# A change to a kernel

A Trainium2 kernel in raw Bass. Each change is traced through the code before it is run; then its result is given, and at the end why.

## The inputs

From the reference program:

~~~python
kernel_name = 'mk_gnn_preln_d4_gnn_r16_37f8c3'
~~~

The reference program's inputs, by name, type and shape:

~~~text
x: float32 [3125, 64]
src: int32 [103125]
dst: int32 [103125]
edge_attr_32: float32 [103125, 32]
edge_attr_64: float32 [103125, 64]
edge_weight: float32 [103125]
edge_weight_n2: float32 [103125]
L0_gnn_W: float32 [64, 64]
L0_gnn_b: float32 [64]
L0_gnn_deg_coeff: float32 [2]
L0_gnn_coeff_param: float32 [3]
L0_gnn_scale_param: float32 [1]
L1_gnn_We: float32 [32, 64]
L1_gnn_be: float32 [64]
L1_gnn_W1: float32 [64, 64]
L1_gnn_b1: float32 [64]
L1_gnn_W2: float32 [64, 64]
L1_gnn_b2: float32 [64]
L1_gnn_eps_gin: float32 []
L1_gnn_gamma: float32 [64]
L1_gnn_beta: float32 [64]
L2_gnn_node_ln_w: float32 [64]
L2_gnn_node_ln_b: float32 [64]
L2_gnn_node_W: float32 [32, 64]
L2_gnn_node_b: float32 [32]
L2_gnn_edge_ln_w: float32 [64]
L2_gnn_edge_ln_b: float32 [64]
L2_gnn_edge_W: float32 [32, 64]
L2_gnn_edge_b: float32 [32]
L2_gnn_red_ln_w: float32 [64]
L2_gnn_red_ln_b: float32 [64]
L2_gnn_red_W: float32 [64, 64]
L2_gnn_red_b: float32 [64]
L3_gnn_W_l: float32 [64, 384]
L3_gnn_W_r: float32 [64, 384]
L3_gnn_att: float32 [6, 64]
L3_gnn_bias: float32 [64]
~~~

## The kernel

This version passes the check below. Parts that the changes do not touch are left out, as marked.

~~~python
import numpy as np
from contextlib import ExitStack, contextmanager
import concourse.bass as bass
from concourse import mybir
F32 = mybir.dt.float32
I32 = mybir.dt.int32
F16 = mybir.dt.float16
BF16 = mybir.dt.bfloat16
ALU = mybir.AluOpType
ACT = mybir.ActivationFunctionType
AX = mybir.AxisListType.X
DVE = mybir.EngineType.DVE
SP = mybir.EngineType.SP
P = 128
N = 3125
E = 103125
D = 64
B = 8
ROWS = B * P
BATCHES = -(-E // (2 * ROWS)) * 2
TILES = BATCHES * B
PAIRS = BATCHES // 2
NB = -(-(N + P) // P)
NPAD = NB * P
# ... lines 25 to 30 left out
H = 6
HP = H // 2
HALF = D // 2
WH = D + 1
ZH = D + 2
FAR = -1.0e30
class Ctx:
# ... lines 38 to 41 left out
    def sb(self, name, shape, dtype=F32):
        return self.stack.enter_context(self.nc.sbuf_tensor(self.phase + name, shape, dtype))
    def ps(self, name, shape, dtype=F32):
        return self.stack.enter_context(self.nc.psum_tensor(self.phase + name, shape, dtype))
    def sem(self, name):
        self.used.append(self.nc.alloc_semaphore(self.phase + name))
        return self.used[-1]
    def sems(self, *names):
        return [self.sem(n) for n in names]
# ... lines 51 to 60 left out
class Chain:
    def __init__(self, engine, sem):
        self.engine, self.sem, self.count = engine, sem, 0
    def __call__(self, ins):
        self.count += 1
        ins.then_inc(self.sem, 1)
        self.engine.wait_ge(self.sem, self.count)
# ... lines 68 to 87 left out
def wait_past(engine, sem, value):
    if not isinstance(value, int) or value > 0:
        engine.wait_ge(sem, value)
def over(ap, n):
    return ap.unsqueeze(2).to_broadcast([ap.shape[0], ap.shape[1], n])
def rows_over(ap, n):
    return ap.unsqueeze(1).to_broadcast([ap.shape[0], n, ap.shape[1]])
def tiles3(ap, a=B):
    return ap.rearrange("p (a b) -> p a b", a=a)
def setup(nc, k, ins):
    with Ctx(nc, "setup_") as c:
# ... lines 99 to 128 left out
        with nc.Block() as block:
# ... lines 130 to 158 left out
            def _(dve):
# ... lines 160 to 171 left out
                step(dve.tensor_tensor(k.dst_rel[:, :], dst_f[:, :], zc[:, :], ALU.subtract))
                step(dve.tensor_scalar(k.win_node[:, :], zc[:, :], k.col0[:, :], None, ALU.add))
                step(dve.tensor_tensor(k.ident[:, :], k.row0[:, :],
                                       k.col0[:, :].to_broadcast([P, P]), ALU.is_equal))
                step(dve.tensor_scalar(k.center[:, :], k.ident[0:D, 0:D], -1.0 / D, None, ALU.add))
                step(dve.tensor_tensor(k.stacked[:, :], k.ident[:, 0:D], k.ident[:, D:P], ALU.add))
# ... lines 178 to 199 left out
                step(dve.tensor_scalar(k.eWw[:, :], k.eW[:, :], k.elw[:, :], None, ALU.mult))
                step(dve.tensor_scalar(k.rWw[:, :], k.rW[0:D, :], k.rlw[:, :], None, ALU.mult))
                step(dve.tensor_copy(k.elb_col[:, :], k.elb[:, 0:1].to_broadcast([D, P])))
                step(dve.tensor_copy(k.rlb_col[:, :], k.rlb[:, 0:1].to_broadcast([D, P])))
# ... lines 204 to 211 left out
                step(dve.memset(att[:, :, D], 1.0))
                step(dve.memset(att[:, :, D + 1], -1.0))
# ... lines 214 to 221 stand in the diff
                          start=True, stop=True).then_inc(done, 1)
# ... lines 223 to 232 stand in the diff
    return ap.rearrange("p (q b) -> p b q", b=NB)[:, b, :]
class Norm:
# ... lines 235 to 239 left out
    def dve(self, dve, step, out, in_, tmp, relu=False):
# ... lines 241 to 243 left out
        step(dve.scalar_tensor_tensor(out, over(s[:, 0, :], D), -1.0 / D, in_, ALU.mult, ALU.add))
# ... lines 245 to 248 left out
        if relu:
            step(dve.scalar_tensor_tensor(out, out, 0.0, over(s[:, 3, :], D), ALU.max, ALU.mult))
        else:
            step(dve.tensor_tensor(out, out, over(s[:, 3, :], D), ALU.mult))
# ... lines 253 to 257 left out
def transposed(pe, k, ps, src):
    for b in range(NB):
        last = pe.transpose(ps[0:D, b * P:(b + 1) * P], src[:, b, :], k.ident[:, :])
    return last
def node0(nc, k):
    with Ctx(nc, "node0_") as c:
        step_s, hT_ready, hTs_ready, wh_ready, nsq_ready, nrm_ready, row_ready, stored = c.sems(
# ... lines 265 to 268 left out
        ps = c.ps("node_ps", [P, 4096])
# ... lines 270 to 328 left out
def node2(nc, k):
    with Ctx(nc, "node2_") as c:
# ... lines 331 to 336 left out
        ps = c.ps("node_ps", [P, 4096])
        chunks = [(o, min(512, NPAD - o)) for o in range(0, NPAD, 512)]
        with nc.Block() as block:
# ... lines 340 to 379 left out
            def _(dve):
# ... lines 381 to 408 left out
                dve.scalar_tensor_tensor(k.wh[:, :, 0:HALF], k.wh[:, :, 0:HALF], 0.01,
                                         k.wh[:, :, 0:HALF], ALU.mult, ALU.max).then_inc(hn_ready, 1)
# ... lines 411 to 422 left out
            def _(sp):
                sp.wait_ge(hn_ready, 1)
                sp.dma_start(k.t_hn.rearrange("(p b) d -> p b d", p=P),
                             k.wh[:, :, 0:HALF]).then_inc(stored, 16)
# ... lines 427 to 432 left out
        ps = c.ps("node_ps", [P, 8, 512])
# ... lines 434 to 466 left out
def node4(nc, k, out):
    L = 1.0507009873554805
    A = 1.6732632423543772
    with Ctx(nc, "node4_") as c:
        step_s, one_summed, two_summed, oT_ready, copied, o_ready, m_ready, e_ready, x_ready, stored = c.sems(
            "dve_step", "summed_by_gpsimd", "summed_by_vector", "heads_t_in_psum", "heads_t_ready", "heads_in_psum", "negative_part_ready", "exp_ready", "x_ready", "out_stored")
        ps = c.ps("node_ps", [P, 4096])
        half = NPAD // 1024 * 512
        oT = k.accT2[0:D, 0:NPAD]
        def part(acc, j):
            return acc[:, j * NPAD:(j + 1) * NPAD]
        with nc.Block() as block:
# ... lines 479 to 496 left out
            def _(act):
                act.wait_ge(oT_ready, 1)
                act.activation(oT[:, 0:half], ps[0:D, 0:half], ACT.Copy).then_inc(copied, 1)
# ... lines 500 to 502 left out
            def _(dve):
# ... lines 504 to 508 left out
                dve.tensor_copy(oT[:, half:NPAD], ps[0:D, half:NPAD]).then_inc(copied, 1)
# ... lines 510 to 527 left out
class Gather:
    def __init__(self, c, k, table, slot, free):
        self.k, self.table, self.slot, self.free = k, table, slot, free
        self.idx = [c.sb(f"gather_idx{h}", [P, B], I32) for h in (0, 1)]
        self.gate = c.sem("pool_gate")
        self.idx_loaded = [c.sem(f"idx_loaded{h}") for h in (0, 1)]
        self.gathered = [c.sem(f"gathered{h}") for h in (0, 1)]
    def load(self, sp, t, h):
        wait_past(sp, self.gathered[h], B * 16 * t)
        sp.dma_start(self.idx[h][:, :], self.k.src_t[:, bass.ds(t * 2 * B + h * B, B)]
                     ).then_inc(self.idx_loaded[h], 16)
    def gather(self, nc, pool, t, h, kept=None):
        n = 2 * t + h + 1
        pool.wait_ge(self.idx_loaded[h], 16 * (t + 1))
        pool.wait_ge(self.free, n)
        if kept:
            wait_past(pool, kept[h], 16 * t)
        pool.sem_inc(self.gate, 1)
        for j in range(B):
            nc.gpsimd.indirect_dma_start(
                self.slot(h, j), None, self.table[:, :],
                bass.IndirectOffsetOnAxis(ap=self.idx[h][:, j:j + 1], axis=0)).then_inc(self.gathered[h], 16)
    def loop(self, nc, pool, kept=None):
        def body(t, last):
            self.gather(nc, pool, t, 0, kept)
            self.gather(nc, pool, t, 1, kept)
        pairs(pool, body)
def window_starts(nc, k, engine, t, h):
# ... lines 556 to 564 stand in the diff
    with Ctx(nc, "edge0_") as c:
        idx = [c.sb(f"gather_idx{q}", [P, PB], I32) for q in (0, 1)]
        g = [c.sb(f"src_rows{q}", [P, PB, WH]) for q in (0, 1)]
        win = [c.sb(f"window{q}", [P, PB, D]) for q in (0, 1)]
        drow = [c.sb(f"dst_row{h}", [P, ROWS], I32) for h in (0, 1)]
        oht = [c.sb(f"onehot_t{h}", [P, ROWS]) for h in (0, 1)]
# ... lines 571 to 582 left out
        idx_loaded = [c.sem(f"idx_loaded{q}") for q in (0, 1)]
        gathered = [c.sem(f"gathered{q}") for q in (0, 1)]
        rows_loaded = [c.sem(f"rows_loaded{h}") for h in (0, 1)]
        win_loaded = [c.sem(f"window_loaded{q}") for q in (0, 1)]
        (oht_ready, wc_ready, wc_read, norm_ready, hi_ready, lo_ready, oh_ready, oh_used, all_summed,
# ... lines 588 to 595 left out
        gate = c.sem("pool_gate")
        with nc.Block() as block:
            @block.sync
            def _(sp):
                def body(t, q, m):
                    wait_past(sp, gathered[q], 16 * PB * m)
                    sp.dma_start(idx[q][:, :], k.src_t[:, bass.ds(t * PB, PB)]).then_inc(idx_loaded[q], 16)
                    for h in (0, 1):
                        wait_past(sp, oht_ready, 2 * t + h - 1)
                        sp.dma_start(drow[h][:, :], k.dst_row[bass.ds(2 * t + h, 1), :].to_broadcast([P, ROWS])
# ... lines 606 to 613 left out
            def _(pool):
                nc.gpsimd.memset(k.sums_t[:, NR:NPAD], 0.0)
                def body(t, q, m):
# ... lines 617 to 620 left out
                    for j in range(PB):
                        nc.gpsimd.indirect_dma_start(
                            g[q][:, j, :], None, k.t_wh[:, :],
                            bass.IndirectOffsetOnAxis(ap=idx[q][:, j:j + 1], axis=0)).then_inc(gathered[q], 16)
                by_parity(pool, body)
            @block.tensor
            def _(pe):
                def expand(t, q, m, h):
                    pe.wait_ge(win_loaded[q], 16 * PB * (m + 1))
                    pe.wait_ge(oht_ready, 2 * t + h + 1)
                    wait_past(pe, wc_read, 2 * t + h)
                    for j in range(B):
                        mm = pe.matmul(wc[:, j, :], oht[h][:, j * P:(j + 1) * P], win[q][:, h * B + j, :],
                                       start=True, stop=True)
                    mm.then_inc(wc_ready, 1)
                def add_up(t, q, j):
                    pe.wait_ge(oh_ready, PB * t + j + 1)
                    first = isinstance(t, int) and t == 0 and j == 0
                    for i, (o, w) in enumerate(CHUNKS):
                        mm = pe.matmul(acc[:, i, 0:w], halves[q][:, j, :, :].rearrange("p a d -> p (a d)"),
                                       ring[j % RING][:, o:o + w], start=first, stop=False)
                    mm.then_inc(oh_used, 1)
# ... lines 643 to 655 left out
                for i, (o, w) in enumerate(CHUNKS):
                    mm = pe.matmul(acc[:, i, 0:w], k.nothing[:, :], ring[RING - 1][:, o:o + w],
                                   start=False, stop=True)
                mm.then_inc(all_summed, 1)
            @block.scalar
            def _(act):
# ... lines 662 to 673 left out
                def high(t, q):
                    act.wait_ge(v_done, t + 1)
                    wait_past(act, oh_used, PB * (t - 1))
                    act.activation(halves[q][:, :, 0, :], v[:, :, :], ACT.Copy).then_inc(hi_ready, 1)
# ... lines 678 to 691 left out
                act.activation(k.sums_t[:, 0:1536].rearrange("p (a b) -> p a b", a=3), acc[:, 0:3, :],
                               ACT.Copy).then_inc(copied, 1)
            @block.vector
            def _(dve):
                def spread(t, h):
                    dve.wait_ge(rows_loaded[h], 16 * (t + 1))
                    wait_past(dve, wc_ready, 2 * t + h - 1)
                    dve.tensor_tensor(tiles3(oht[h][:, :]), tiles3(drow[h][:, :]),
                                      over(k.win_node[:, bass.ds(t * PB + h * B, B)], P),
                                      ALU.is_equal).then_inc(oht_ready, 1)
                def one(t, q, j):
                    wait_past(dve, oh_used, PB * t + j + 1 - RING)
                    dve.tensor_scalar(ring[j % RING][:, :], k.node_row[:, :], col[q][:, j:j + 1],
                                      mag[q][:, j:j + 1], ALU.is_equal, ALU.mult).then_inc(oh_ready, 1)
# ... lines 706 to 713 left out
                def both_norms(t, q):
                    dve.tensor_tensor(s[:, 1, :], g[q][:, :, D], nrm[q][:, 1, :], ALU.mult).then_inc(norms_done, 1)
                    wait_past(dve, oh_ready, PB * (t - 1))
                    dve.tensor_copy(col[q][:, :], k.src_f[:, bass.ds(t * PB, PB)]).then_inc(col_done, 1)
# ... lines 718 to 835 left out
def accumulate(nc, dve, k, ps, rows, t, h, n, added):
    for j, base in enumerate(window_starts(nc, k, DVE, t, h)):
        dve.wait_ge(added[j - 2], n if j != 1 else n + 1)
        acc = k.acc[j % 2][0:rows, bass.ds(base, P)]
        dve.tensor_tensor(acc, acc, ps[0:rows, j, :], ALU.add).then_inc(added[j], 1)
def edge1(nc, k):
    with Ctx(nc, "edge1_") as c:
        g = [c.sb(f"src_rows{h}", [P, B, D]) for h in (0, 1)]
        ea = [c.sb(f"edge_attr{h}", [32, ROWS]) for h in (0, 1)]
        oh = [c.sb(f"onehot{h}", [P, B, P]) for h in (0, 1)]
# ... lines 846 to 857 stand in the diff
                def body(t, last):
                    for h in (0, 1):
                        ga.load(sp, t, h)
                        sp.wait_ge(m_ready, 2 * t + h + 1)
                        sp.dma_start(ea[h][:, :], k.ea32[bass.ds(2 * t + h, 1)].rearrange("a f e -> (a f) e")
# ... lines 863 to 865 left out
            def _(pool):
                ga.loop(nc, pool)
            @block.tensor
            def _(pe):
                def messages(n, h, tt):
                    pe.wait_ge(msg_ready, n)
                    pe.wait_ge(ea_ready[h], 16 * tt)
                    pe.wait_ge(ga.gathered[h], B * 16 * tt)
                    pe.matmul(m[h][:, :, :], k.ident[:, :], g[h][:, :, :], start=True, stop=False)
                    for j in range(B):
                        mm = pe.matmul(m[h][:, j, :], ea[h][:, j * P:(j + 1) * P], k.We[:, :],
                                       start=False, stop=(j == B - 1))
                    mm.then_inc(m_ready, 1)
# ... lines 879 to 881 left out
                def body(t, last):
                    for h in (0, 1):
# ... lines 884 to 887 left out
                        pe.wait_ge(oh_ready, n)
                        pe.wait_ge(msg_ready, n + 2)
                        for j in range(B):
                            mm = pe.matmul(sp_[h][:, j, :], msg[h][:, j, :], oh[h][:, j, :],
                                           start=True, stop=True)
                        mm.then_inc(sums_ready, 1)
# ... lines 894 to 905 left out
            def _(dve):
                dve.sem_inc(added[B - 2], 1)
# ... lines 908 to 937 stand in the diff
        (hep_ready, sq1, std1_ready, inv1, he_sc, he_b, cat_ready, catTp_ready, catT_ready, rp_ready,
         sq2, std2_ready, inv2, u_sc, u_b, oh_ready, msg_ready, sums_ready, ones_ready) = c.sems(
            "he_in_psum", "squares1_done", "std1_ready", "inverse1_done", "he_scaled", "he_shifted",
# ... lines 941 to 948 stand in the diff
                def body(t, last):
# ... lines 950 to 956 stand in the diff
            def _(pool):
                ga.loop(nc, pool)
            @block.tensor
# ... lines 960 to 968 stand in the diff
                    pe.wait_ge(oh_ready, n)
                    for j in range(B):
                        mm = pe.matmul(sums[:, j, :], msg[h][:, j, :], oh[h][:, j, :], start=True, stop=True)
                    mm.then_inc(sums_ready, 1)
                pe.sem_inc(catTp_ready, 2)
                edge_part(0, 1)
                pe.wait_ge(ones_ready, 1)
                def body(t, first, last):
                    for h in (0, 1):
# ... lines 978 to 998 stand in the diff
                                pe.wait_ge(added[B - 1], n)
                            sum_up(n - 1, 1 - h)
                ends_apart(pe, body)
                pe.wait_ge(added[B - 1], BATCHES + 1)
                sum_up(BATCHES, 1)
            @block.scalar
            def _(act):
# ... lines 1006 to 1014 left out
                root(hep[:, :, HALF:HALF + D], 0, 1, sq1, std1_ready)
                def body(t, first, last):
# ... lines 1017 to 1023 stand in the diff
                        act.wait_ge(rp_ready, n)
                        root(rp[:, :, D:2 * D], 1, n, sq2, std2_ready)
                ends_apart(act, body)
            @block.vector
# ... lines 1028 to 1035 stand in the diff
                    dve.wait_ge(inv1, n)
# ... lines 1037 to 1047 stand in the diff
                    dve.wait_ge(inv2, n)
# ... lines 1049 to 1055 stand in the diff
                                             ALU.mult, ALU.max).then_inc(msg_ready, 1)
                def add(n, h, t):
                    dve.wait_ge(sums_ready, n)
                    accumulate(nc, dve, k, sums, D + 1, t, h, n, added)
                def body(t, first, last):
                    for h in (0, 1):
# ... lines 1062 to 1074 stand in the diff
def edge3a(nc, k):
    with Ctx(nc, "edge3a_") as c:
        g = [c.sb(f"src_rows{h}", [P, B, D]) for h in (0, 1)]
        win = [c.sb(f"window{h}", [P, B, D]) for h in (0, 1)]
        drow = [c.sb(f"dst_row{h}", [P, ROWS], I32) for h in (0, 1)]
        oht = [c.sb(f"onehot_t{h}", [P, ROWS]) for h in (0, 1)]
        hcT = [c.sb(f"both_ends_t{h}", [P, ROWS]) for h in (0, 1)]
        terms = c.sb("terms", [P, B, H * ZH])
        scs = [c.sb(f"scores{h}", [P, H, B]) for h in (0, 1)]
        scT = [c.sb(f"scores_t{h}", [H * B, P]) for h in (0, 1)]
# ... lines 1085 to 1090 stand in the diff
        stored = [c.sem(f"scores_stored{h}") for h in (0, 1)]
# ... lines 1092 to 1097 stand in the diff
            def _(sp):
                def load(t, h):
                    n = 2 * t + h + 1
                    sp.wait_ge(hcTp_ready, n)
                    sp.wait_ge(oht_ready, n)
                    sp.dma_start(drow[h][:, :], k.dst_row[bass.ds(2 * t + h, 1), :].to_broadcast([P, ROWS])
                                 ).then_inc(rows_ready[h], 16)
                    for j, base in enumerate(window_starts(nc, k, SP, t, h)):
                        sp.dma_start(win[h][:, j, :], k.t_h3[bass.ds(base, P), :]
                                     ).then_inc(win_ready[h], 16)
                ga.load(sp, 0, 0)
                ga.load(sp, 0, 1)
                load(0, 0)
                load(0, 1)
                def body(t, last):
                    for h in (0, 1):
                        sp.wait_ge(ga.gathered[h], B * 16 * (t + 1))
                        if not last:
                            ga.load(sp, t + 1, h)
                        sp.dma_start(k.kept[bass.ds(2 * t + h, 1)].rearrange("a p (b d) -> (a p) b d", b=B),
# ... lines 1118 to 1121 left out
                for h in (0, 1):
                    sp.wait_ge(kept[h], 16 * PAIRS)
            @block.gpsimd
            def _(pool):
                ga.loop(nc, pool, kept)
            @block.tensor
            def _(pe):
# ... lines 1129 to 1131 left out
                def turn(n, h, tt):
                    pe.wait_ge(hcT_ready, n)
                    pe.wait_ge(oht_ready, n + 2)
                    pe.wait_ge(win_ready[h], B * 16 * tt)
                    for j in range(B):
                        cols = slice(j * P, (j + 1) * P)
                        pe.matmul(hcTp[D:P, cols], win[h][:, j, :], oht[h][:, cols], start=True, stop=True)
                    pe.wait_ge(ga.gathered[h], B * 16 * tt)
                    for j in range(B):
                        cols = slice(j * P, (j + 1) * P)
                        mm = pe.matmul(hcTp[0:D, cols], g[h][:, j, :], k.ident[:, :], start=True, stop=True)
                    mm.then_inc(hcTp_ready, 1)
                def project(n, h, q):
                    pe.wait_ge(terms_ready, 4 * (n - 1) + q + 1)
                    for i in (0, 1):
                        j = 2 * q + i
                        mm = pe.matmul(zp[q % 2][:, i, 0:H * ZH], hcT[h][:, j * P:(j + 1) * P],
                                       k.Wz[:, :], start=True, stop=True)
                    mm.then_inc(z_ready, 1)
# ... lines 1151 to 1169 left out
                turn_scores(BATCHES, 1)
            @block.scalar
            def _(act):
                act.sem_inc(hcT_ready, 1)
                act.sem_inc(scT_ready, 1)
                def turned(n, h):
                    act.wait_ge(hcTp_ready, n + 2)
                    act.wait_ge(z_ready, 4 * n)
                    act.activation(hcT[h][:, :], hcTp[:, :], ACT.Copy).then_inc(hcT_ready, 1)
                def store(n, h, at, tt):
                    act.wait_ge(scTp_ready, n + 2)
                    wait_past(act, stored[h], 16 * tt)
                    act.activation(scT[h][:, :], scTp[:, :], ACT.Copy).then_inc(scT_ready, 1)
                    act.wait_ge(scT_ready, n + 1)
                    act.dma_start(k.scores_d[:, bass.ds(at, 1)].rearrange("h a b e -> h (a b) e"),
# ... lines 1185 to 1195 left out
                with act.Fori(2, PAIRS - 1) as t:
                    body(t, False, False)
                body(PAIRS - 1, False, True)
                store(BATCHES, 1, BATCHES - 1, PAIRS - 1)
                for h in (0, 1):
                    act.wait_ge(stored[h], 16 * PAIRS)
            @block.vector
            def _(dve):
# ... lines 1204 to 1214 stand in the diff
                    dve.wait_ge(summed, 2 * n + q // 2 + 1)
                    dve.scalar_tensor_tensor(terms[:, 2 * q:2 * q + 2, :], zp[q % 2][:, :, 0:H * ZH], 0.0,
                                             rows_over(k.att_z[:, :], 2), ALU.max, ALU.mult
                                             ).then_inc(terms_ready, 1)
                def sum_terms(n, h, half):
                    dve.wait_ge(terms_ready, 4 * (n - 1) + 2 * half + 4)
                    dve.wait_ge(scTp_ready, n)
                    j = half * B // 2
# ... lines 1223 to 1234 stand in the diff
                            onehot_t(n + 2, h, t + 1)
                        weigh(n, 2)
# ... lines 1237 to 1239 left out
def softmax(nc, k):
# ... lines 1241 to 1243 left out
    with Ctx(nc, "softmax_") as c:
# ... lines 1245 to 1247 left out
        end = c.sb("ends", [Q, TILES])
# ... lines 1249 to 1260 left out
        ps = c.ps("carry_ps", [P, 512])
        with nc.Block() as block:
# ... lines 1263 to 1302 left out
            def _(dve):
                step = Chain(dve, step_s)
                passes = [0]
                def scan(out, data, flags, op0, op1, nothing, back, heads=H, ready=None):
# ... lines 1307 to 1318 left out
                    dve.tensor_copy(edge[:, 1, 0:heads], carry[:, 0:1].to_broadcast([Q, heads])).then_inc(edge_ready, 1)
# ... lines 1320 to 1329 left out
                step(dve.tensor_tensor(keep[:, :], ids[:, 1:TILES + 1], ids[:, 0:TILES], ALU.is_equal))
# ... lines 1331 to 1334 left out
                step(dve.tensor_tensor(loop[:, 0, :], ids[:, 1:TILES + 1], src[:, :], ALU.is_equal))
                scan(times, loop, keep, ALU.mult, ALU.add, 0.0, False, 1)
                step(dve.tensor_scalar(times[:, :, :], times[:, :, :], 1.0, None, ALU.is_equal))
# ... lines 1338 to 1352 left out
def edge3b(nc, k):
    POOL_T, ACT_T = range(0, 5), range(5, 8)
    with Ctx(nc, "edge3b_") as c:
        raw = [c.sb(f"alpha_t{h}", [H * B, P]) for h in (0, 1)]
        al = [c.sb(f"alpha{h}", [P, H, B]) for h in (0, 1)]
        st = [c.sb(f"src_rows{h}", [P, B, D]) for h in (0, 1)]
        hp = [c.sb(f"weighted{h}", [P, B, H, D]) for h in (0, 1)]
# ... lines 1360 to 1365 stand in the diff
            "alpha_in_psum", "alpha_ready", "weighted_by_gpsimd",
            "weighted_by_scalar", "onehot_ready", "accumulator_zeroed")
        summed = [c.sem(f"sums_in_psum{j}") for j in range(B)]
        added = [c.sem(f"added{j}") for j in range(B)]
        starts = [0, 0, 0, 0, 1, 1, 1, 2]
        def weigh(engine, h, tiles):
            a, b = tiles[0], tiles[-1] + 1
            rows = st[h][:, a:b, :].unsqueeze(2).to_broadcast([P, b - a, H, D])
            weights = al[h][:, :, a:b].rearrange("p h b -> p b h").unsqueeze(3).to_broadcast([P, b - a, H, D])
            return engine.tensor_tensor(hp[h][:, a:b, :, :], rows, weights, ALU.mult)
        with nc.Block() as block:
            @block.sync
            def _(sp):
                def body(t, last):
                    for h in (0, 1):
                        n = 2 * t + h + 1
                        at = bass.ds(2 * t + h, 1)
# ... lines 1383 to 1402 left out
            def _(act):
                act.sem_inc(hp_act, 2)
                def body(t, last):
                    for h in (0, 1):
# ... lines 1407 to 1410 left out
                        for j in ACT_T:
                            for a in range(H):
                                w = act.activation(hp[h][:, j, a, :], st[h][:, j, :], ACT.Copy,
# ... lines 1414 to 1417 left out
            def _(pe):
                pe.sem_inc(alp_ready, 2)
                pe.sem_inc(summed[B - 1], 2)
                def alphas(h, tt):
                    pe.wait_ge(raw_ready[h], 16 * tt)
                    pe.matmul(alp[h][:, :], raw[h][:, :], k.ident[0:H * B, 0:H * B], start=True,
                              stop=True).then_inc(alp_ready, 1)
                alphas(0, 1)
                def body(t, last):
                    for h in (0, 1):
# ... lines 1428 to 1430 left out
                        pe.wait_ge(oh_ready, n)
                        pe.wait_ge(hp_pool, n + 2)
                        for j in range(B):
# ... lines 1434 to 1437 left out
                            for i in range(HP):
                                mm = pe.matmul(sums[j % 4][:, i, :],
                                               hp[h][:, j, 2 * i:2 * i + 2, :].rearrange("p a d -> p (a d)"),
                                               oh[h][:, j, :], start=True, stop=True)
                            mm.then_inc(summed[j], 1)
                pairs(pe, body)
            @block.vector
            def _(dve):
# ... lines 1446 to 1449 left out
                def prepare(n, h, t):
                    dve.wait_ge(alp_ready, n + 2)
# ... lines 1452 to 1458 stand in the diff
                def body(t, last):
                    for h in (0, 1):
# ... lines 1461 to 1463 left out
                        for j, base in enumerate(window_starts(nc, k, DVE, t, h)):
                            dve.wait_ge(summed[j], n + 2 if j == B - 1 else n)
                            dve.wait_ge(added[j - 2], n + starts[j - 2] - (j < 2))
                            acc = acc3[j % 2][:, :, bass.ds(base, P)]
                            dve.tensor_tensor(acc, acc, sums[j % 4][:, :, :], ALU.add).then_inc(added[j], 1)
                pairs(dve, body)
def build(nc, ins, out):
    k = Kept()
    dram = lambda name, shape: nc.dram_tensor(name, shape, F32).ap()
    k.t_wh = dram("table_wh", (NPAD, WH))
    k.t_h = dram("table_h", (NPAD, D))
    k.t_hn = dram("table_hn", (NPAD, HALF))
    k.t_h3 = dram("table_h3", (NPAD, D))
    k.kept = dram("kept_rows", (BATCHES, P, B * D))
    k.scores_d = dram("scores_by_head", (H, BATCHES, B, P))
    k.src_run = ins["src_run"]
    k.src_t, k.dst_row, k.ea32, k.ea64, k.dst_seq = (
        ins["src_t"], ins["dst_row"], ins["ea32"], ins["ea64"], ins["dst_seq"])
    with Ctx(nc) as c:
# ... lines 1483 to 1490 left out
        k.dst_rel = c.sb("dst_rel", [P, TILES])
        k.win_node = c.sb("win_node", [P, TILES])
        k.w_pos = c.sb("w_pos", [P, TILES])
        k.w_neg = c.sb("w_neg", [P, TILES])
        k.ident = c.sb("ident", [P, P])
        k.row0 = c.sb("row0", [P, P])
# ... lines 1497 to 1500 left out
        k.center = c.sb("center", [D, D])
        k.W0 = c.sb("W0", [D + 1, D])
        widths = [2, 3, 1, 1, D, HALF, D, D, D, D, D, D, D, D, H * D]
# ... lines 1504 to 1515 left out
        k.nW = c.sb("nW", [D + 1, HALF])
        k.elw = c.sb("elw", [D, 1])
        k.elb = c.sb("elb", [D, 1])
        k.eW = c.sb("eW", [D, HALF])
# ... lines 1520 to 1522 left out
        k.Wz = c.sb("Wz", [P, H * ZH])
        k.att_z = c.sb("att_z", [P, H * ZH])
# ... lines 1525 to 1532 stand in the diff
        k.rlb_col = c.sb("rlb_col", [D, P])
        with Ctx(nc, "layer0_") as layer:
            k.node_row = layer.sb("node_row", [P, NR], F16)
# ... lines 1536 to 1556 left out
def kernel(x, src, dst, edge_attr_32, edge_attr_64, edge_weight, edge_weight_n2, L0_gnn_W, L0_gnn_b,
# ... lines 1558 to 1564 left out
    def padded(a, rows, fill=0):
        a = np.asarray(a)
        out = np.full((rows,) + a.shape[1:], fill, a.dtype)
        out[:a.shape[0]] = a
# ... lines 1569 to 1574 stand in the diff
    def row(a):
        return np.ascontiguousarray(np.asarray(a).reshape(1, -1))
    def vec(a):
        return np.ascontiguousarray(np.asarray(a).reshape(-1))
    def col(a):
        return np.ascontiguousarray(np.asarray(a).reshape(-1, 1))
    seq = np.full((BATCHES + 1) * ROWS, -2, np.int32)
    seq[0] = -1
    seq[1:1 + BATCHES * ROWS] = padded(dst, TILES * P, N)
    arrays = {
        "x": padded(x, NPAD),
        "src_t": by_tile(src), "dst_t": by_tile(dst, N),
# ... lines 1587 to 1593 stand in the diff
        "nWT": np.asarray(L2_gnn_node_W).T, "nb": row(L2_gnn_node_b),
        "elw": col(L2_gnn_edge_ln_w), "elb": col(L2_gnn_edge_ln_b),
        "eWT": np.asarray(L2_gnn_edge_W).T,
        "rlw": col(L2_gnn_red_ln_w), "rlb": col(L2_gnn_red_ln_b),
        "rWT": np.asarray(L2_gnn_red_W).T, "rb": row(L2_gnn_red_b),
        "Wl": L3_gnn_W_l, "Wr": L3_gnn_W_r,
        "vectors": np.concatenate([vec(v) for v in (
# ... lines 1601 to 1605 left out
    arrays = {f"in_{name}": np.ascontiguousarray(a) for name, a in arrays.items()}
    ins = {name[3:]: nc.dram_tensor(name, a.shape, mybir.dt.from_np(a.dtype), kind="ExternalInput").ap()
# ... lines 1608 to 1611 left out
~~~

## The check

Each version is built for the chip and then run in the instruction-level simulator with its race detector on. The run must end, and the outputs must be finite and agree with the reference within bounds. A version can fail by a data race, a semaphore race, a deadlock, NaN or inf, wrong values, a read of memory that it has not written, or a refusal by the build. The simulator fills memory that was never written with NaN and refuses most reads of bytes that still belong to an earlier tile. The race detector takes semaphore waits and drains, with what follows from them, as order. Queue order serves between TensorE's matmuls and transposes, except in the row-tile case below; on another engine it does not order a compute instruction's write after an earlier compute instruction's read, whatever the distance. It also counts as data races, when nothing orders them, two engines on one PSUM bank and 32-partition quadrant, reads included; two matmuls from different row tiles of one tiling mode into one bank and quadrant; and two Pool instructions in which different Q7 cores both read or both write the same 16 partitions, the cores being counted from each operand's start partition. A wait on an engine's compute instruction covers its earlier compute instructions. Most reads of SBUF or PSUM bytes last written under another tensor's name are refused, padding included.

## Change 1, to the kernel above

~~~diff
--- before.py
+++ after.py
@@ -214,8 +214,9 @@
         with nc.psum_tensor("fold", [P, 512], F32) as fold, nc.Block() as block:
             @block.tensor
             def _(pe):
-                pe.matmul(fold[0:D, 0:HALF], k.center[:, :], k.eWw[:, :], start=True, stop=True)
-                pe.matmul(fold[0:D, 64:64 + D], k.center[:, :], k.rWw[:, :], start=True, stop=True)
+                for o in (0, D):
+                    pe.matmul(fold[o:o + D, 0:HALF], k.center[:, :], k.eWw[:, :], start=True, stop=True)
+                    pe.matmul(fold[o:o + D, 64:64 + D], k.center[:, :], k.rWw[:, :], start=True, stop=True)
                 pe.matmul(fold[:, 128:128 + HALF], k.elb_col[:, :], k.eW[:, :],
                           start=True, stop=True)
                 pe.matmul(fold[:, 192:192 + D], k.rlb_col[:, :], k.rW[0:D, :],
@@ -223,10 +224,12 @@
             @block.vector
             def _(dve):
                 dve.wait_ge(done, 1)
-                dve.tensor_copy(k.eR[:, 0:HALF], fold[0:D, 0:HALF])
-                dve.tensor_copy(k.eR[:, HALF:HALF + D], k.center[:, :])
-                dve.tensor_copy(k.rR[:, 0:D], fold[0:D, 64:64 + D])
-                dve.tensor_copy(k.rR[:, D:2 * D], k.center[:, :])
+                dve.tensor_copy(k.eR[:, 0:HALF], fold[:, 0:HALF])
+                dve.tensor_copy(k.rR[:, 0:D], fold[:, 64:64 + D])
+                for o in (0, D):
+                    own = k.ident[o:o + D, o:o + D]
+                    dve.tensor_scalar(k.eR[o:o + D, HALF:HALF + D], own, -1.0 / D, None, ALU.add)
+                    dve.tensor_scalar(k.rR[o:o + D, D:2 * D], own, -1.0 / D, None, ALU.add)
                 dve.tensor_tensor(k.ec[:, :], fold[:, 128:128 + HALF], k.eb[:, :], ALU.add)
                 dve.tensor_tensor(k.rc[:, :], fold[:, 192:192 + D], k.rb[:, :], ALU.add)
 def block_columns(ap, b):
@@ -556,9 +559,11 @@
     return nc.values_load_multi_w_load_instructions(
         k.dst_i[0:1, bass.ds(t * 2 * B + h * B, B)], [engine], min_val=0, max_val=N,
         skip_runtime_bounds_check_because="dst is a node's number, 0 to N - 1, or N in the padding")[1]
-def onehot(dve, k, out, t, h):
-    return dve.tensor_tensor(out, over(k.dst_rel[:, bass.ds(t * 2 * B + h * B, B)], P),
-                             rows_over(k.row0[:, :], B), ALU.is_equal)
+def onehot(dve, k, out, t, h, row):
+    a = row.shape[1]
+    own = k.dst_rel[:, bass.ds(t * 2 * B + h * B, B)].unsqueeze(2).unsqueeze(3)
+    return dve.tensor_tensor(out.rearrange("p b (a w) -> p b a w", a=a), own.to_broadcast([P, B, a, P // a]),
+                             row.unsqueeze(1).to_broadcast([P, B, a, P // a]), ALU.is_equal)
 def edge0(nc, k):
     RING = 8
     CHUNKS = [(o, min(512, NR - o)) for o in range(0, NR, 512)]
@@ -846,12 +851,14 @@
         msg = [c.sb(f"msg{h}", [P, B, D]) for h in (0, 1)]
         m = [c.ps(f"msg_ps{h}", [P, B, D]) for h in (0, 1)]
         sp_ = [c.ps(f"sums_ps{h}", [D, B, P]) for h in (0, 1)]
+        row = c.ps("columns_ps", [P, 1, P])
         ea_ready = [c.sem(f"edge_attr_loaded{h}") for h in (0, 1)]
         oh_ready, m_ready, msg_ready, sums_ready = c.sems(
             "onehot_ready", "msg_in_psum", "msg_ready", "sums_in_psum")
         ga = Gather(c, k, k.t_h, lambda h, j: g[h][:, j, :], m_ready)
         added = [c.sem(f"added{j}") for j in range(B)]
         cleared = c.sem("accumulators_cleared")
+        row_ready = c.sem("columns_in_psum")
         with nc.Block() as block:
             @block.sync
             def _(sp):
@@ -908,30 +915,32 @@
                 dve.sem_inc(added[B - 1], 2)
                 for acc in k.acc:
                     dve.memset(acc, 0.0).then_inc(cleared, 1)
-                onehot(dve, k, oh[0][:, :, :], 0, 0).then_inc(oh_ready, 1)
+                dve.tensor_copy(row[:, 0, :], k.row0[:, :]).then_inc(row_ready, 1)
+                dve.wait_ge(row_ready, 1)
+                onehot(dve, k, oh[0][:, :, :], 0, 0, row[:, :, :]).then_inc(oh_ready, 1)
                 dve.wait_ge(cleared, 2)
                 def body(t, last):
                     for h in (0, 1):
                         n = 2 * t + h + 1
                         if not (last and h):
-                            onehot(dve, k, oh[1 - h][:, :, :], t + h, 1 - h).then_inc(oh_ready, 1)
+                            onehot(dve, k, oh[1 - h][:, :, :], t + h, 1 - h, row[:, :, :]).then_inc(oh_ready, 1)
                         dve.wait_ge(sums_ready, n + 2)
                         accumulate(nc, dve, k, sp_[h], D, t, h, n, added)
                 pairs(dve, body)
 def edge2(nc, k):
     with Ctx(nc, "edge2_") as c:
-        cat = [c.sb(f"cat{h}", [P, B, D]) for h in (0, 1)]
-        ea = [c.sb(f"edge_attr{h}", [D, ROWS]) for h in (0, 1)]
+        cat = [c.sb(f"cat{h}", [P, B // 2, 2, D]) for h in (0, 1)]
+        ea = [c.sb(f"edge_attr{h}", [P, B // 2, P]) for h in (0, 1)]
         oh = [c.sb(f"onehot{h}", [P, B, P]) for h in (0, 1)]
         msg = [c.sb(f"msg{h}", [P, B, D + 1]) for h in (0, 1)]
-        catT = c.sb("cat_t", [D, ROWS])
+        catT = c.sb("cat_t", [P, B // 2, P])
         junk = c.sb("squares", [P, 2, B, D])
         st = c.sb("stat", [P, 6, B])
         he = c.sb("he_pre", [P, B, HALF])
         he2 = c.sb("he_pre2", [P, B, HALF])
         u, u2 = c.sb("u", [P, B, D]), c.sb("u2", [P, B, D])
         hep = c.ps("he_ps", [P, B, P])
-        catTp = c.ps("cat_t_ps", [D, ROWS])
+        catTp = c.ps("cat_t_ps", [P, B // 2, P])
         rp = c.ps("msg_ps", [P, B, P])
         sums = c.ps("sums_ps", [D + 1, B, P])
         ea_ready = [c.sem(f"edge_attr_loaded{h}") for h in (0, 1)]
@@ -941,8 +950,11 @@
             "cat_ready", "cat_t_in_psum", "cat_t_ready", "msg_in_psum", "squares2_done", "std2_ready",
             "inverse2_done", "msg_scaled", "msg_shifted", "onehot_ready", "msg_ready", "sums_in_psum",
             "ones_ready")
-        ga = Gather(c, k, k.t_hn, lambda h, j: cat[h][:, j, 0:HALF], catTp_ready)
+        ga = Gather(c, k, k.t_hn, lambda h, j: cat[h][:, j % 4, j // 4, 0:HALF], catTp_ready)
         added = [c.sem(f"added{j}") for j in range(B)]
+        row_ready = c.sem("columns_in_psum")
+        fixed = c.ps("constants_ps", [P, 512])
+        row, ec, rc = fixed[:, 0:P].unsqueeze(1), fixed[:, P:P + HALF], fixed[:, 2 * P:2 * P + D]
         with nc.Block() as block:
             @block.sync
             def _(sp):
@@ -950,7 +962,7 @@
                     for h in (0, 1):
                         ga.load(sp, t, h)
                         wait_past(sp, hep_ready, 2 * t + h - 1)
-                        sp.dma_start(ea[h][:, :], k.ea64[bass.ds(2 * t + h, 1)].rearrange("a f e -> (a f) e")
+                        sp.dma_start(ea[h][:, :, :].rearrange("p i e -> p (i e)"), k.ea64[bass.ds(2 * t + h, 1)].rearrange("a f e -> (a f) e")
                                      ).then_inc(ea_ready[h], 16)
                 pairs(sp, body)
             @block.gpsimd
@@ -960,9 +972,11 @@
             def _(pe):
                 def edge_part(h, tt):
                     pe.wait_ge(ea_ready[h], 16 * tt)
-                    for j in range(B):
-                        mm = pe.matmul(hep[:, j, 0:HALF + D], ea[h][:, j * P:(j + 1) * P], k.eR[:, :],
-                                       start=True, stop=True)
+                    for i in range(B // 2):
+                        for a in (0, 1):
+                            half = slice(a * D, (a + 1) * D)
+                            mm = pe.matmul(hep[:, 4 * a + i, 0:HALF + D], ea[h][half, i, :], k.eR[half, :],
+                                           start=True, stop=True)
                     mm.then_inc(hep_ready, 1)
                 def sum_up(n, h):
                     pe.wait_ge(msg_ready, n)
@@ -978,21 +992,20 @@
                         n = 2 * t + h + 1
                         pe.wait_ge(ga.gathered[h], B * 16 * (t + 1))
                         pe.wait_ge(cat_ready, n)
-                        for j in range(B):
-                            if j == 0:
-                                mm = pe.matmul(catTp[:, 0:P], cat[h][:, 0, :], k.ident[:, :],
-                                               start=True, stop=True)
-                            else:
-                                mm = pe.transpose(catTp[:, j * P:(j + 1) * P], cat[h][:, j, :], k.ident[:, :])
+                        for i in range(B // 2):
+                            mm = pe.transpose(catTp[:, i, :], cat[h][:, i, :, :].rearrange("p a d -> p (a d)"),
+                                              k.ident[:, :])
                         mm.then_inc(catTp_ready, 1)
                         if not (last and h):
                             edge_part(1 - h, t + 1 + h)
                         pe.wait_ge(catT_ready, n)
                         if not (first and h == 0):
                             pe.wait_ge(u_sc, n - 1)
-                        for j in range(B):
-                            mm = pe.matmul(rp[:, j, :], catT[:, j * P:(j + 1) * P], k.rR[:, :],
-                                           start=True, stop=True)
+                        for i in range(B // 2):
+                            for a in (0, 1):
+                                half = slice(a * D, (a + 1) * D)
+                                mm = pe.matmul(rp[:, 4 * a + i, :], catT[half, i, :], k.rR[half, :],
+                                               start=True, stop=True)
                         mm.then_inc(rp_ready, 1)
                         if not (first and h == 0):
                             if not (first and h == 1):
@@ -1017,7 +1030,7 @@
                     for h in (0, 1):
                         n = 2 * t + h + 1
                         act.wait_ge(catTp_ready, n + 2)
-                        act.activation(catT[:, :], catTp[:, :], ACT.Copy).then_inc(catT_ready, 1)
+                        act.activation(catT[:, :, :], catTp[:, :, :], ACT.Copy).then_inc(catT_ready, 1)
                         if not (last and h):
                             act.wait_ge(hep_ready, n + 1)
                             root(hep[:, :, HALF:HALF + D], 0, n + 1, sq1, std1_ready)
@@ -1028,8 +1041,12 @@
             def _(dve):
                 dve.sem_inc(added[B - 2], 1)
                 dve.sem_inc(added[B - 1], 2)
+                dve.tensor_copy(fixed[:, 0:P], k.row0[:, :]).then_inc(row_ready, 1)
+                dve.tensor_copy(ec, k.ec[:, :]).then_inc(row_ready, 1)
+                dve.tensor_copy(rc, k.rc[:, :]).then_inc(row_ready, 1)
                 dve.memset(msg[0][:, :, D], 1.0)
                 dve.memset(msg[1][:, :, D], 1.0).then_inc(ones_ready, 1)
+                dve.wait_ge(row_ready, 3)
                 def edge_row(n, h):
                     dve.wait_ge(std1_ready, n)
                     dve.reciprocal(st[:, 2, :], st[:, 1, :]).then_inc(inv1, 1)
@@ -1037,11 +1054,12 @@
                     dve.tensor_tensor(he[:, :, :], hep[:, :, 0:HALF], over(st[:, 2, :], HALF),
                                       ALU.mult).then_inc(he_sc, 1)
                     dve.wait_ge(he_sc, n)
-                    dve.tensor_tensor(he2[:, :, :], he[:, :, :], rows_over(k.ec[:, :], B),
+                    dve.tensor_tensor(he2[:, :, :], he[:, :, :], rows_over(ec, B),
                                       ALU.add).then_inc(he_b, 1)
                     dve.wait_ge(he_b, n)
-                    dve.scalar_tensor_tensor(cat[h][:, :, HALF:D], he2[:, :, :], 0.01, he2[:, :, :],
-                                             ALU.mult, ALU.max).then_inc(cat_ready, 1)
+                    two = he2[:, :, :].rearrange("p (a i) d -> p a i d", a=2)
+                    dve.scalar_tensor_tensor(cat[h][:, :, :, HALF:D].rearrange("p i a d -> p a i d"), two, 0.01,
+                                             two, ALU.mult, ALU.max).then_inc(cat_ready, 1)
                 def message(n, h):
                     dve.wait_ge(std2_ready, n)
                     dve.reciprocal(st[:, 5, :], st[:, 4, :]).then_inc(inv2, 1)
@@ -1049,7 +1067,7 @@
                     dve.tensor_tensor(u[:, :, :], rp[:, :, 0:D], over(st[:, 5, :], D),
                                       ALU.mult).then_inc(u_sc, 1)
                     dve.wait_ge(u_sc, n)
-                    dve.tensor_tensor(u2[:, :, :], u[:, :, :], rows_over(k.rc[:, :], B),
+                    dve.tensor_tensor(u2[:, :, :], u[:, :, :], rows_over(rc, B),
                                       ALU.add).then_inc(u_b, 1)
                     dve.wait_ge(u_b, n)
                     dve.scalar_tensor_tensor(msg[h][:, :, 0:D], u2[:, :, :], 0.01, u2[:, :, :],
@@ -1062,13 +1080,13 @@
                         n = 2 * t + h + 1
                         edge_row(n, h)
                         if not (first and h == 0):
-                            onehot(dve, k, oh[1 - h][:, :, :], t - 1 + h, 1 - h).then_inc(oh_ready, 1)
+                            onehot(dve, k, oh[1 - h][:, :, :], t - 1 + h, 1 - h, row).then_inc(oh_ready, 1)
                         if not first:
                             add(n - 2, h, t - 1)
                         if not (first and h == 0):
                             message(n - 1, 1 - h)
                 ends_apart(dve, body)
-                onehot(dve, k, oh[1][:, :, :], PAIRS - 1, 1).then_inc(oh_ready, 1)
+                onehot(dve, k, oh[1][:, :, :], PAIRS - 1, 1, row).then_inc(oh_ready, 1)
                 add(BATCHES - 1, 0, PAIRS - 1)
                 message(BATCHES, 1)
                 add(BATCHES, 1, PAIRS - 1)
@@ -1085,6 +1103,7 @@
         hcTp = c.ps("both_ends_t_ps", [P, ROWS])
         zp = [c.ps(f"z_ps{b}", [P, 2, 512]) for b in (0, 1)]
         scTp = c.ps("scores_t_ps", [H * B, P])
+        nums = c.ps("window_nodes_ps", [P, 2, B])
         rows_ready = [c.sem(f"rows_loaded{h}") for h in (0, 1)]
         win_ready = [c.sem(f"window_loaded{h}") for h in (0, 1)]
         kept = [c.sem(f"rows_kept{h}") for h in (0, 1)]
@@ -1092,6 +1111,7 @@
         oht_ready, hcTp_ready, hcT_ready, z_ready, terms_ready, summed, scTp_ready, scT_ready = c.sems(
             "onehot_ready", "both_ends_t_in_psum", "both_ends_t_ready", "z_in_psum", "terms_ready",
             "terms_summed", "scores_t_in_psum", "scores_t_ready")
+        nums_ready = c.sem("window_nodes_in_psum")
         ga = Gather(c, k, k.t_h3, lambda h, j: g[h][:, j, :], hcTp_ready)
         with nc.Block() as block:
             @block.sync
@@ -1204,11 +1224,16 @@
                 dve.sem_inc(oht_ready, 2)
                 dve.sem_inc(terms_ready, 2)
                 dve.sem_inc(summed, 4)
+                def nodes(n, h, t):
+                    dve.wait_ge(oht_ready, n)
+                    dve.tensor_copy(nums[:, h, :], k.win_node[:, bass.ds(t * 2 * B + h * B, B)]
+                                    ).then_inc(nums_ready, 1)
                 def onehot_t(n, h, t):
+                    dve.wait_ge(nums_ready, n)
                     dve.wait_ge(hcTp_ready, n)
                     dve.wait_ge(rows_ready[h], 16 * (t + 1))
                     dve.tensor_tensor(tiles3(oht[h][:, :]), tiles3(drow[h][:, :]),
-                                      over(k.win_node[:, bass.ds(t * 2 * B + h * B, B)], P),
+                                      over(nums[:, h, :], P),
                                       ALU.is_equal).then_inc(oht_ready, 1)
                 def weigh(n, q):
                     dve.wait_ge(z_ready, 4 * (n - 1) + q + 9)
@@ -1223,12 +1248,16 @@
                     dve.tensor_reduce(scs[h][:, :, j:j + B // 2].rearrange("p h b -> p b h"),
                                       terms[:, j:j + B // 2, :].rearrange("p b (h f) -> p b h f", h=H),
                                       AX, ALU.add).then_inc(summed, 1)
+                nodes(1, 0, 0)
+                nodes(2, 1, 0)
                 onehot_t(1, 0, 0)
                 onehot_t(2, 1, 0)
                 def body(t, last):
                     for h in (0, 1):
                         n = 2 * t + h + 1
                         weigh(n, 0)
+                        if not last:
+                            nodes(n + 2, h, t + 1)
                         weigh(n, 1)
                         sum_terms(n, h, 0)
                         if not last:
@@ -1360,6 +1389,8 @@
         oh = [c.sb(f"onehot{h}", [P, B, P]) for h in (0, 1)]
         alp = [c.ps(f"alpha_ps{h}", [P, H * B]) for h in (0, 1)]
         sums = [c.ps(f"sums_ps{i}", [P, HP, P]) for i in range(4)]
+        row = c.ps("columns_ps", [P, 1, P])
+        row_ready = c.sem("columns_in_psum")
         raw_ready = [c.sem(f"alpha_loaded{h}") for h in (0, 1)]
         st_ready = [c.sem(f"rows_loaded{h}") for h in (0, 1)]
         alp_ready, al_ready, hp_pool, hp_act, oh_ready, zeroed = c.sems(
@@ -1452,7 +1483,9 @@
                     dve.wait_ge(hp_pool, n)
                     dve.wait_ge(hp_act, n)
                     dve.tensor_copy(al[h][:, :, :].rearrange("p h b -> p (h b)"), alp[h][:, :]).then_inc(al_ready, 1)
-                    onehot(dve, k, oh[h][:, :, :], t, h).then_inc(oh_ready, 1)
+                    onehot(dve, k, oh[h][:, :, :], t, h, row[:, :, :]).then_inc(oh_ready, 1)
+                dve.tensor_copy(row[:, 0, :], k.row0[:, :]).then_inc(row_ready, 1)
+                dve.wait_ge(row_ready, 1)
                 prepare(1, 0, 0)
                 dve.memset(k.accT[:, :], 0.0).then_inc(zeroed, 1)
                 dve.wait_ge(zeroed, 1)
@@ -1525,8 +1558,8 @@
         k.Wl_h = c.sb("Wl_h", [P, HP, D])
         k.eWw = c.sb("eWw", [D, HALF])
         k.rWw = c.sb("rWw", [D, D])
-        k.eR = c.sb("eR", [D, HALF + D])
-        k.rR = c.sb("rR", [D, 2 * D])
+        k.eR = c.sb("eR", [P, HALF + D])
+        k.rR = c.sb("rR", [P, 2 * D])
         k.ec = c.sb("ec", [P, HALF])
         k.rc = c.sb("rc", [P, D])
         k.elb_col = c.sb("elb_col", [D, P])
@@ -1569,6 +1602,9 @@
         return out
     def by_tile(a, fill=0):
         return np.ascontiguousarray(padded(a, TILES * P, fill).reshape(TILES, P).T)
+    def by_half_batch_t(a):
+        a = by_batch_t(a).reshape(BATCHES, a.shape[1], 2, ROWS // 2)
+        return np.ascontiguousarray(a.transpose(0, 2, 1, 3).reshape(BATCHES, -1, ROWS // 2))
     def by_batch_t(a):
         a = padded(a, TILES * P)
         return np.ascontiguousarray(a.reshape(BATCHES, ROWS, a.shape[1]).transpose(0, 2, 1))
@@ -1587,7 +1623,7 @@
         "src_run": padded(src, TILES * P).reshape(P, TILES),
         "dst_row": padded(dst, TILES * P, N).reshape(BATCHES, ROWS), "dst_seq": seq,
         "w_t": by_tile(edge_weight), "w2_t": by_tile(edge_weight_n2),
-        "ea32": by_batch_t(edge_attr_32), "ea64": by_batch_t(edge_attr_64),
+        "ea32": by_batch_t(edge_attr_32), "ea64": by_half_batch_t(edge_attr_64),
         "W0": L0_gnn_W, "b0": row(L0_gnn_b),
         "We": L1_gnn_We, "W1": L1_gnn_W1, "b1": col(L1_gnn_b1),
         "W2": L1_gnn_W2, "b2": row(L1_gnn_b2),
~~~

### Trace

1. The diff, in order.
 - setup: the `fold` matmuls run for o = 0 and 64. `k.eR` and `k.rR` fill 128 partitions, and their center columns come from `k.ident[o:o+D, o:o+D]`.
 - `onehot`: takes `row` and uses 4-D patterns.
 - edge1: new PSUM `row` and semaphore `row_ready`.
 - edge2: `cat`, `ea`, `catT`, `catTp` are re-laid as pairs of tiles (i, a). `fixed` in PSUM holds row, ec, rc. Matmuls use K=64 halves.
 - edge3a: PSUM `nums`, semaphore `nums_ready`, function `nodes`.
 - edge3b: PSUM `row`.
 - build and host: `eR`, `rR` are [P, ...], and `by_half_batch_t` re-lays `ea64`.

2. Setup fold. `pe.matmul(fold[o:o + D, 0:HALF], k.center, k.eWw)` has K=64 from partition 0, so row tile 0 both times. Outputs are partitions 0-63 and 64-127, column tiles 0 and 64. One row tile in one bank takes queue order. Each `start=True` clears bits but no data, and nothing accumulates later. `done` sits on the last matmul and covers the earlier ones. The copies of `fold[:, 0:32]` and `fold[:, 64:128]` read only written partitions. The center block ident-1/64 on rows 64-127 uses `ident[64:128, 64:128]`, with input and output both starting at 64. `ident` and `center` were written under `step`. All 96 columns of eR and 128 of rR are written, disjointly.

3. PSUM space. edge1: `m` 2 x 2 KiB, `sp_` 2 x 4 KiB, row 512 B: 7 banks. edge2: hep 2, catTp [128,4,128] fp32 = 2048 B 1, rp 2, sums 2, fixed 1: 8. edge3a: hcTp 2, zp 4, scTp 1, nums 1: 8. edge3b: alp 2, sums 4, row 1: 7. Could `nums` (64 B) be packed behind `scTp` (512 B) in one bank, where TensorE writes while VectorE reads? Dense packing in edge3b would put alp at 0-383, sums0 at 384-1919 and sums1 at 1920-3455, whose first [P,128] output crosses byte 2048. The Trainium skill's PSUM page says one matmul output stays within one bank, and that kernel passes, so tensors start on banks. `nums` has its own.

4. Row tiles in edge2. `hep[:, 4 * a + i, 0:HALF + D]` with `ea[h][half, i, :]`: a=0 gives slots 0-3, bytes 0-2047, bank 0, row tile 0. a=1 gives slots 4-7, bank 1, row tile 64. `rp[:, 4 * a + i, :]` splits likewise. Do different row tiles ever meet in a bank? The first, middle and last calls use the same a-to-bank map, and the transposes (K=128) write catTp, the sums (K=128) another tensor. None meet. The increment on the a=1, i=3 matmul covers earlier ones; the Trainium skill's TensorE page says matmuls complete in program order.

5. Data layout in edge2. Gather slot j lands in `cat[h][:, j % 4, j // 4, 0:HALF]`, so j=5 is i=1, a=1. The transpose of `cat[h][:, 1, :, :]` puts tile 5's features on partitions 64-127 of `catTp[:, 1, :]`. ACT copies it to catT, and `catT[half, 1, :]` with `rR[64:128]` gives rp slot 5. On the host, (BATCHES,64,1024) reshapes to (.,64,2,512), then (.,2,64,512), then (.,128,512): partition 64a+f, column 128i+e, which is tile 4a+i. In the reshape `a.shape[1]` is still 64 from the original array. The DMA moves [128,512] on both sides. The leaky output view "p i a d -> p a i d" of shape [128,2,4,32] matches `two`, whose index 4a+i equals the he2 tile.

6. Is tile 0's replacement of a start matmul by `pe.transpose` harmful? Tile 4 formerly opened the second bank by transpose alone, and nothing adds into catTp. A transpose of fp32 keeps its dtype. Closed.

7. Reuse in edge2. catTp at n is overwritten only after PE's `wait_ge(catT_ready, n-1)` for rp(n-1). catT at n is written after `catTp_ready` n+2, whose transposes follow the rp(n-1) matmuls in PE order. ea reload at n waits for hep_ready n-2. Those waits all survive.

8. PSUM constants. `row_ready` gets 3 increments, and `dve.wait_ge(row_ready, 3)` precedes every reader. Only VectorE touches that bank. The inputs of `onehot` are dst_rel (SBUF) and row (PSUM); of he2, he (SBUF) and ec (PSUM). At most one PSUM tensor input each, as the Trainium skill's PSUM page requires, and all writes are fp32. In edge1 and edge3b the wait for 1 precedes the first onehot. Every printed caller passes the new argument. Shapes are [P,8,1,128] on all operands.

9. nums in edge3a. oht_ready starts at 2. `nodes(1,0,0)` waits 1 and `nodes(2,1,0)` waits 2, leaving nums_ready 2. onehot_t(1) and (2) wait 1 and 2 and bring oht_ready to 4. In t=0, h=0, `nodes(3,0,1)` waits 3, the completion of onehot_t(1), the earlier reader of `nums[:, 0, :]`. onehot_t(3) then waits for nums_ready 3. A middle trip t=20, h=1: n=42, nodes(44) waits 44, reached by onehot_t(42). In the last pair neither is issued, since `not last` guards both. No cycle: each waits for something earlier on the same queue.

10. Operand rank. Does `scalar_tensor_tensor` take three free dims? The cat output steps a by 64, i by 128, d by 1, which cannot merge; all other printed uses have two or fewer. The skill gives tensor_tensor three 3-D patterns and no immediate, but does not state this instruction's limit. This stays open as a build risk; no printed line shows a refusal.

11. Weighing. Races, layouts and counts close. The riskiest new access is the pair of row tiles writing hep and rp, closed by slot `4 * a + i`, which gives each row tile its own bank. The open item is the three-dim leaky output. The forecast is a pass, with a build refusal as the main alternative.

Verdict before the run: it passes the check (chance of passing: 72 in 100).

### Result

The version was refused by the build.

~~~text
AssertionError: scalar_tensor_tensor: out lowers to [[512, 128], [64, 2], [128, 4], [1, 32]], which has 3 free dimensions of more than one element; the compiler back end takes at most two besides the partition dimension (contiguous dimensions merge: slice or rearrange the operand so that they do, or issue one scalar_tensor_tensor per outer index) (the compiler back end: "ScalarTensorTensor instruction requires 2D or 3D inputs")
  line 1088, in _: ends_apart(dve, body)
  line 84, in ends_apart: body(0, True, False)
  line 1081, in body: edge_row(n, h)
  line 1061, in edge_row: dve.scalar_tensor_tensor(cat[h][:, :, :, HALF:D].rearrange("p i a d -> p a i d"), two, 0.01,
~~~

## Trying a fix

Step 10 left exactly this open. In the message's output pattern, `[64, 2]` is a, `[128, 4]` is i and `[1, 32]` is d: three free dimensions against a limit of two. Fixing a in each of two instructions removes one dimension and keeps the paired layout.

~~~diff
--- before.py
+++ after.py
@@ -1058,7 +1058,9 @@
                                       ALU.add).then_inc(he_b, 1)
                     dve.wait_ge(he_b, n)
-                    two = he2[:, :, :].rearrange("p (a i) d -> p a i d", a=2)
-                    dve.scalar_tensor_tensor(cat[h][:, :, :, HALF:D].rearrange("p i a d -> p a i d"), two, 0.01,
-                                             two, ALU.mult, ALU.max).then_inc(cat_ready, 1)
+                    for a in (0, 1):
+                        four = he2[:, 4 * a:4 * a + 4, :]
+                        leaky = dve.scalar_tensor_tensor(cat[h][:, :, a, HALF:D], four, 0.01, four,
+                                                         ALU.mult, ALU.max)
+                    leaky.then_inc(cat_ready, 1)
                 def message(n, h):
                     dve.wait_ge(std2_ready, n)
~~~

Each output is now [128, 4, 32] with steps 128 and 1, and each input is contiguous. The two writes are disjoint. One increment on the second instruction keeps `cat_ready` at n and covers the first; the later wait on `he_sc` still covers both reads of `he2` before its rewrite. The other new vector operands have at most two free dimensions after merging. The main risk is a fault that the build refusal hid, such as one in the row tiles or PSUM constants. Chance of passing: 86 in 100.

The patched version passed the check.

The run confirms that one instruction per value of a clears the refusal and that no other check fails; the patched version was not run on a chip. The patch cures the fault for the check. The paired layout, row tiles and PSUM constants all stay, and no wait is added. It gives up only the single instruction: each batch now issues two. No other printed `scalar_tensor_tensor` operand needs mending.

## Why change 1 failed

The deciding rule comes from the message: the build accepts at most two free dimensions of more than one element for a `scalar_tensor_tensor` operand, counted after contiguous ones merge. Before the change, `cat[h][:, :, HALF:D]` walked the tiles in plain order with one step, so it had two free dimensions, 8 by 32. That kept the line within the limit.

On a chip. The build refuses this version, so no program exists and nothing reaches a chip.

The trace in hindsight. Step 10 reached the deciding operand and worked out its steps correctly, then left it as "a build risk", and step 11 put a pass above it. The assumption was that an operand with three free dimensions might be accepted. The other printed uses, such as `k.wh[:, :, 0:HALF]`, `u2[:, :, :]` and the `terms` slice in `weigh`, all fit two. That pattern hinted at a limit but did not state one. The rule had to be known, and the shape was printed in full. In step 3, the argument that tensors start on banks because edge3b passes is an inference; the patched version's pass shows that the PSUM space suffices, but does not prove that reasoning. The patched version keeps the layouts, row tiles and `nums` waits that the other steps cleared.

To carry over. When a re-layout turns a tile index into a permuted pair, write out step and count for each `scalar_tensor_tensor` operand and merge what is contiguous: an operand with more than two free dimensions of more than one element left is refused by the build.
